# Reordering of the per-batch attention schedule on the SP, Vector and Tensor queues around the shared MISC PSUM bank

A Trainium2 kernel in raw Bass, reviewed for correctness before it was run.

## The reference

~~~python
import numpy as np
import jax
import jax.numpy as jnp
def _softmax(x, axis=-1):
    return jax.nn.softmax(x, axis=axis)
def _gelu(x):
    return jax.nn.gelu(x, approximate=True)
def _silu(x):
    return jax.nn.silu(x)
def _sigmoid(x):
    return jax.nn.sigmoid(x)
def _layernorm(x, axis=-1, eps=1e-05):
    m = jnp.mean(x, axis=axis, keepdims=True)
    v = jnp.var(x, axis=axis, keepdims=True)
    return (x - m) / jnp.sqrt(v + eps)
def _scatter_add(tgt, idx, src, axis=0):
    return tgt.at[idx].add(src)
def _segment_sum(src, seg, n):
    return jax.ops.segment_sum(src, seg, n)
kernel_name = 'mk_xattn_ffn_d1_seqx_r8_0e5efb'
def setup_inputs(seed: int=0):
    np.random.seed(seed)
    _w = jnp.asarray
    def _rec_inputs():
        import jax
        import jax.numpy as jnp
        _rk = jax.random.key(seed)
        x = -0.0002928 + 1 * jax.random.normal(jax.random.fold_in(_rk, 1), (16, 128, 256), jnp.float32)
        _lenS = 128 - jax.random.randint(jax.random.fold_in(_rk, 7), (16,), 0, max(1, 128 // 4) + 1, jnp.int32)
        _lenS2 = 128 - jax.random.randint(jax.random.fold_in(_rk, 8), (16,), 0, max(1, 128 // 4) + 1, jnp.int32)
        _ctx_2048P = jax.random.normal(jax.random.fold_in(_rk, 11), (16, 16, 256), jnp.float32)
        _ctx_2048c = jax.random.dirichlet(jax.random.fold_in(_rk, 511), 0.3 * jnp.ones((16,), jnp.float32), (16, 128))
        _ctx_2048t = jnp.einsum('bsk,bkd->bsd', _ctx_2048c, _ctx_2048P)
        _ctx_2048t = _ctx_2048t * jax.lax.rsqrt(jnp.mean(jnp.square(_ctx_2048t)) + 1e-12) * 0.953939
        ctx_2048 = -1.39393e-06 + 0.999914 * (_ctx_2048t + 0.3 * jax.random.normal(jax.random.fold_in(_rk, 611), (16, 128, 256), jnp.float32))
        _validS = jnp.arange(128)[None, :] < _lenS[:, None]
        _validS2 = jnp.arange(128)[None, :] < _lenS2[:, None]
        _causal = jnp.tril(jnp.ones((128, 128), dtype=bool))
        mask_Bx1x2048_fk1 = jnp.where(jnp.ones((16, 1, 256), dtype=bool), 1.0, 0.0).astype(jnp.float32)
        return (x, ctx_2048, mask_Bx1x2048_fk1)
    x, ctx_2048, mask_Bx1x2048_fk1 = _rec_inputs()
    def _L0_xattn_setup():
        import math
        import jax, jax.numpy as jnp
        import numpy as np
        SIZE = 128
        HEADS = 16
        HEAD_DIM = SIZE // HEADS
        B, T, S = (2, 256, 256)
        NEG = 1000000.0
        key = jax.random.key(seed)
        ks = jax.random.split(key, 10)
        target = jax.random.normal(ks[0], (B, SIZE, T), dtype=jnp.float32)
        source = jax.random.normal(ks[1], (B, SIZE, S), dtype=jnp.float32)
        target_mask = (jax.random.uniform(ks[2], (B, 1, T)) > 0.1).astype(jnp.float32)
        source_mask = (jax.random.uniform(ks[3], (B, 1, S)) > 0.1).astype(jnp.float32)
        scale = 1.0 / math.sqrt(SIZE)
        Wq = jax.random.normal(ks[4], (SIZE, SIZE), dtype=jnp.float32) * scale
        Wk = jax.random.normal(ks[5], (SIZE, SIZE), dtype=jnp.float32) * scale
        Wv = jax.random.normal(ks[6], (SIZE, SIZE), dtype=jnp.float32) * scale
        bq = jax.random.normal(ks[7], (SIZE,), dtype=jnp.float32) * 0.01
        bk = jax.random.normal(ks[8], (SIZE,), dtype=jnp.float32) * 0.01
        bv = jax.random.normal(ks[9], (SIZE,), dtype=jnp.float32) * 0.01
        return {'target': target, 'source': source, 'target_mask': target_mask, 'source_mask': source_mask, 'Wq': Wq, 'bq': bq, 'Wk': Wk, 'bk': bk, 'Wv': Wv, 'bv': bv}
    _L0_xattn_all = _L0_xattn_setup()
    _L0_xattn_in = {k: v for k, v in _L0_xattn_all.items() if k in ('Wq', 'bq', 'Wk', 'bk', 'Wv', 'bv')}
    del _L0_xattn_all
    def _L0_ffn_setup():
        import jax, jax.numpy as jnp
        import numpy as np
        EPS = 1e-05
        ACT_BITS = 8
        QB = 2 ** (ACT_BITS - 1) - 1
        def _act_quant(x):
            scale = QB / jnp.maximum(jnp.max(jnp.abs(x), axis=-1, keepdims=True), EPS)
            q = jnp.clip(jnp.round(x * scale), -QB - 1, QB) / scale
            return x + jax.lax.stop_gradient(q - x)
        def _weight_quant(w):
            scale = 1.0 / jnp.maximum(jnp.mean(jnp.abs(w)), EPS)
            q = jnp.clip(jnp.round(w * scale), -1.0, 1.0) / scale
            return w + jax.lax.stop_gradient(q - w)
        def _bitlinear(x, w):
            return jnp.einsum('bsd,od->bso', _act_quant(x), _weight_quant(w))
        key = jax.random.key(seed)
        k1, k2, k3 = jax.random.split(key, 3)
        d_model, hidden = (256, 4 * 256)
        x = jax.random.normal(k1, (2, 256, d_model), dtype=jnp.float32)
        w_norm = jnp.ones((d_model,), dtype=jnp.float32)
        w_gv = jax.random.normal(k2, (2 * hidden, d_model), dtype=jnp.float32) * 0.02
        w_out = jax.random.normal(k3, (d_model, hidden), dtype=jnp.float32) * 0.02
        return {'x': x, 'w_norm': w_norm, 'w_gv': w_gv, 'w_out': w_out}
    _L0_ffn_all = _L0_ffn_setup()
    _L0_ffn_in = {k: v for k, v in _L0_ffn_all.items() if k in ('w_norm', 'w_gv', 'w_out')}
    del _L0_ffn_all
    return {'x': x, 'ctx_2048': ctx_2048, 'mask_Bx1x2048_fk1': mask_Bx1x2048_fk1, 'L0_xattn_Wq': _L0_xattn_in['Wq'], 'L0_xattn_bq': _L0_xattn_in['bq'], 'L0_xattn_Wk': _L0_xattn_in['Wk'], 'L0_xattn_bk': _L0_xattn_in['bk'], 'L0_xattn_Wv': _L0_xattn_in['Wv'], 'L0_xattn_bv': _L0_xattn_in['bv'], 'L0_ffn_w_norm': _L0_ffn_in['w_norm'], 'L0_ffn_w_gv': _L0_ffn_in['w_gv'], 'L0_ffn_w_out': _L0_ffn_in['w_out']}
def reference(x, ctx_2048, mask_Bx1x2048_fk1, L0_xattn_Wq, L0_xattn_bq, L0_xattn_Wk, L0_xattn_bk, L0_xattn_Wv, L0_xattn_bv, L0_ffn_w_norm, L0_ffn_w_gv, L0_ffn_w_out):
    import jax
    import jax.numpy as jnp
    def _L0_xattn_ref(target, source, target_mask, source_mask, Wq, bq, Wk, bk, Wv, bv):
        import math
        import jax, jax.numpy as jnp
        import numpy as np
        SIZE = 128
        HEADS = 16
        HEAD_DIM = SIZE // HEADS
        B, T, S = (2, 256, 256)
        NEG = 1000000.0
        b, _, t = target.shape
        s = source.shape[-1]
        q = jnp.einsum('oc,bct->bot', Wq, target) + bq[None, :, None]
        k = jnp.einsum('oc,bcs->bos', Wk, source) + bk[None, :, None]
        v = jnp.einsum('oc,bcs->bos', Wv, source) + bv[None, :, None]
        q = q.reshape(b, HEADS, HEAD_DIM, t)
        k = k.reshape(b, HEADS, HEAD_DIM, s)
        v = v.reshape(b, HEADS, HEAD_DIM, s)
        dot = jnp.einsum('bhdt,bhds->bhts', q, k) / math.sqrt(HEAD_DIM)
        mask = target_mask[:, :, :, None] * source_mask[:, :, None, :]
        dot = mask * dot - (1.0 - mask) * NEG
        amap = jax.nn.softmax(dot, axis=-1) * mask
        out = jnp.einsum('bhts,bhds->bhdt', amap, v)
        return out.reshape(b, HEADS * HEAD_DIM, t)
    def _L0_ffn_ref(x, w_norm, w_gv, w_out):
        import jax, jax.numpy as jnp
        import numpy as np
        EPS = 1e-05
        ACT_BITS = 8
        QB = 2 ** (ACT_BITS - 1) - 1
        def _act_quant(x):
            scale = QB / jnp.maximum(jnp.max(jnp.abs(x), axis=-1, keepdims=True), EPS)
            q = jnp.clip(jnp.round(x * scale), -QB - 1, QB) / scale
            return x + jax.lax.stop_gradient(q - x)
        def _weight_quant(w):
            scale = 1.0 / jnp.maximum(jnp.mean(jnp.abs(w)), EPS)
            q = jnp.clip(jnp.round(w * scale), -1.0, 1.0) / scale
            return w + jax.lax.stop_gradient(q - w)
        def _bitlinear(x, w):
            return jnp.einsum('bsd,od->bso', _act_quant(x), _weight_quant(w))
        residual = x
        h = x * jax.lax.rsqrt(jnp.mean(x * x, axis=-1, keepdims=True) + EPS) * w_norm
        gv = _bitlinear(h, w_gv)
        value, gate = jnp.split(gv, 2, axis=-1)
        u = value * jax.nn.silu(gate)
        out = _bitlinear(u, w_out)
        return residual + out
    x = x + _L0_xattn_ref(_layernorm(x, axis=-1), ctx_2048, mask_Bx1x2048_fk1, mask_Bx1x2048_fk1, L0_xattn_Wq, L0_xattn_bq, L0_xattn_Wk, L0_xattn_bk, L0_xattn_Wv, L0_xattn_bv)
    x = x + _L0_ffn_ref(_layernorm(x, axis=-1), L0_ffn_w_norm, L0_ffn_w_gv, L0_ffn_w_out)
    return x
_drawn_inputs = setup_inputs
def setup_inputs(seed=0):
    import zlib
    import numpy as np
    out = dict(_drawn_inputs(seed))
    spreads = {'L0_ffn_w_norm': (1.0, 0.6)}
    factors = {'L0_xattn_bq': 8.0,
     'L0_xattn_bk': 64.0,
     'L0_xattn_bv': 64.0,
     'L0_ffn_w_gv': 8.0,
     'L0_ffn_w_out': 8.0}
    for name, (base, spread) in spreads.items():
        noise = np.random.default_rng([zlib.crc32(name.encode()), seed]).standard_normal(out[name].shape)
        drawn = base * np.exp(spread * noise) if base else spread * noise
        out[name] = jnp.asarray(drawn.astype(out[name].dtype))
    for name, factor in factors.items():
        out[name] = (out[name] * factor).astype(out[name].dtype)
    return out
~~~

## The kernel before

This version passed the check below.

Parts that the change does not touch are left out, as marked.

~~~python
from contextlib import ExitStack
import concourse.bass as bass
from concourse import mybir
F32 = mybir.dt.float32
BF16 = mybir.dt.bfloat16
ALU = mybir.AluOpType
ACT = mybir.ActivationFunctionType
AX = mybir.AxisListType
P = 128
HEADS = 16
HD = 8
STRIPS = 4
SLOTS = HEADS // STRIPS
NEG = 1000000.0
EPS = 1e-5
QB = 127.0
ROUND = 12582912.0
DEPTH = 4
PRODUCT_ROWS = 6 * HD
MASK_ROWS = 6
MAX_ROW = 96
S_ROWS = MAX_ROW
ST_ROWS = 128
STACK_DMAS = 8
SLOT_STEP = P + HD
PAD_V = SLOTS * SLOT_STEP
S_BANK, ST_BANK, O_BANK, MISC = 0, 4, 6, 7
GATE_BANK, VALUE_BANK, UT_BANK, HT_BANK, OUT_BANK = 0, 2, 4, 5, 6
def build(nc, x, ctx_in, mask, wq, bq, wk, bk, wv, bv, w_norm, w_gv, w_out, out):
    B, C, T = x.shape
    D = T
    HID = w_out.shape[1]
    TB = T // P
    GCH = w_gv.shape[0] // P
    OCH = w_out.shape[0] // P
    HCH = HID // P
    KCH = D // P
    HALF = HID // 2
    XC = 4
    BC = B // XC
    assert C == P and T == 2 * P and B == 16 and HALF == 512
    scratch_parts = nc.dram_tensor("scratch_parts", [DEPTH, 6, P, T], BF16, kind="Internal").ap()
    scratch_mask = nc.dram_tensor("scratch_mask", [B, 2 * MASK_ROWS, T], BF16, kind="Internal").ap()
    with ExitStack() as ctx:
        def sb(name, shape, dt=F32, stack=ctx):
            return stack.enter_context(nc.sbuf_tensor(name, shape, dt))
        def sem(name):
            return ctx.enter_context(nc.semaphore(name))
        X = sb("X", [P, B, T])
# ... lines 50 to 126 left out
        ps = ctx.enter_context(nc.psum_tensor("ps", [P, 8, 512], F32))
# ... lines 128 to 149 left out
        s_qk = sem("qk_projected")
        s_qkf = sem("qk_evacuated")
        s_hi = sem("hi_ready")
        s_r1 = sem("rest_ready")
# ... lines 154 to 164 left out
        s_mT = sem("max_transposed")
        s_mTe = sem("max_evacuated")
        s_mrow = [[sem(f"max_rows{c}_{h}") for h in range(2)] for c in range(DEPTH)]
        s_ST = sem("scoresT_ready")
# ... lines 169 to 196 left out
        f_st = [sem(f"ffn_stored{c}") for c in range(2)]
        def bank(k, n=512, lo=0):
            return ps[:, k, lo:lo + n]
        block = ctx.enter_context(nc.Block())
        def batch(rnd, r):
            return rnd * DEPTH + r
        def uses(rnd, r):
            return rnd + r // DEPTH
        @block.sync
        def _(sp):
            sp.dma_start(mask16[:], mask.rearrange("b o t -> b (o t)")).then_inc(ld_w, 16)
            for n, w in enumerate((wq, wk, wv)):
                sp.dma_start(wqkv[:, n, :], w).then_inc(ld_w, 16)
            for n, b_ in enumerate((bq, bk)):
                sp.dma_start(brow[0:1, n, :], b_.rearrange("(o c) -> o c", o=1)).then_inc(ld_w, 16)
            sp.dma_start(bvB[:], bv.rearrange("(o c) -> o c", o=1).to_broadcast([P, P])).then_inc(ld_w, 16)
            for c in range(XC):
                sp.dma_start(X[:, c * BC:(c + 1) * BC, :],
                             x[c * BC:(c + 1) * BC].rearrange("b c t -> c b t")).then_inc(ld_x[c], 16)
            for b in range(3):
                sp.dma_start(ctxr[:, b, :], ctx_in[b]).then_inc(ld_c[b], 16)
            sp.dma_start(wraw[:], w_gv.rearrange("(g p) d -> p g d", p=P)).then_inc(ld_gv, 16)
            for c in range(XC):
                sp.dma_start(maskB[:, c * BC:(c + 1) * BC, :],
                             mask[c * BC:(c + 1) * BC].rearrange("b o t -> o b t").to_broadcast([P, BC, T])
                             ).then_inc(ld_m[c], 16)
            sp.dma_start(wnB[:], w_norm.rearrange("(o c) -> o c", o=1).to_broadcast([P, D])).then_inc(ld_wn, 16)
            sp.wait_ge(wq_set, 1)
            sp.dma_start(wraw[:, 0:OCH * HID], w_out.rearrange("(g p) d -> p g d", p=P)).then_inc(ld_wo, 16)
            sp.wait_ge(mrows_set, 1)
            sp.dma_start(scratch_mask, mrows[:]).then_inc(smask_set, 16)
            sp.wait_ge(smask_set, 16)
            def write_parts(rnd, r):
                sp.wait_ge(s_lo, batch(rnd, r) + 1)
                if isinstance(rnd, int) and batch(rnd, r) < DEPTH:
                    pass
                else:
                    sp.wait_ge(s_stk[r % DEPTH], uses(rnd, r) * 16 * STACK_DMAS)
                sp.dma_start(scratch_parts[r % DEPTH].rearrange("a p t -> p a t"),
                             parts[:, r % 2]).then_inc(s_scrw[r % 2], 16)
            def load_masks_and_keys(rnd, r):
                buf = r % DEPTH
                b = batch(rnd, r)
                if not (isinstance(rnd, int) and b < DEPTH):
                    sp.wait_ge(s_ST, HEADS * (b - 3) + 1)
                for n, stk in enumerate((qstk, kstk)):
                    rows = scratch_mask[b, n * MASK_ROWS:(n + 1) * MASK_ROWS, :]
                    sp.dma_start(stk[PRODUCT_ROWS:PRODUCT_ROWS + MASK_ROWS, buf],
                                 rows.unsqueeze(1).to_broadcast([MASK_ROWS, HEADS, T])).then_inc(s_stk[buf], 16)
                sp.wait_ge(s_scrw[r % 2], 16 * (2 * rnd + r // 2 + 1))
                load_rows(kstk, buf, 3, 0)
            def load_queries(rnd, r):
                load_rows(qstk, r % DEPTH, 0, 1)
            def load_rows(stk, buf, lo, keep):
                src = scratch_parts[buf].rearrange("a (d g) t -> a d (g t)", d=HD)
                rows = stk[:, buf].rearrange("p g t -> p (g t)")
                at = 0
                for n in (3, 2, 1):
                    first = lo if keep else lo + 3 - n
                    sp.dma_start(rows[at:at + n * HD, :],
                                 src[first:first + n].rearrange("a d x -> (a d) x")).then_inc(s_stk[buf], 16)
                    at += n * HD
            def load_max(rnd, r, h):
                sp.wait_ge(s_mTe, 2 * batch(rnd, r) + h + 1)
                for part in range(2):
                    dst = qstk[MAX_ROW + part:MAX_ROW + part + 1, r % DEPTH, 8 * h:8 * h + 8, :]
                    sp.dma_start(dst.rearrange("p g (k t) -> p (g k) t", k=TB),
                                 mTs[HEADS * part:HEADS * (part + 1), h, :]).then_inc(s_mrow[r % DEPTH][h], 16)
            def merge_slot3(rnd, r):
                sp.wait_ge(s_shuf, batch(rnd, r) + 1)
                for j in range(STRIPS):
                    rows = slice(32 * j + 24, 32 * j + 32)
                    sp.dma_start(numden[rows, 0], numden[rows, 1]).then_inc(s_bl, 16)
            def iteration(rnd, r, first=False, ahead=True, last=False):
                stacks = ahead or r + 2 < DEPTH
                if stacks:
                    load_masks_and_keys(rnd, r + 2)
                load_max(rnd, r, 1)
                if stacks:
                    load_queries(rnd, r + 2)
                if not first:
                    merge_slot3(rnd, r - 1)
                if not last:
                    load_max(rnd, r + 1, 0)
                if ahead:
                    write_parts(rnd, r + 3)
            sp.wait_ge(stack_set, 2)
            write_parts(0, 0)
            load_masks_and_keys(0, 0)
            load_queries(0, 0)
            write_parts(0, 1)
            sp.wait_ge(stack_set, 4)
            load_masks_and_keys(0, 1)
            load_queries(0, 1)
            write_parts(0, 2)
            load_max(0, 0, 0)
            sp.wait_ge(stack_set, 2 * DEPTH)
            iteration(0, 0, first=True)
            with sp.Fori(0, 3) as rnd:
                for r in range(DEPTH):
                    iteration(rnd, r + 1)
            iteration(3, 1, ahead=False)
            iteration(3, 2, ahead=False)
            iteration(3, 3, ahead=False, last=True)
            merge_slot3(3, 3)
            def store(b, par):
                sp.wait_ge(f_o, b + 1)
                sp.dma_start(out[b], fin[:, par, :]).then_inc(f_st[par], 16)
            store(0, 0)
            with sp.Fori(0, 7) as pair:
                store(pair * 2 + 1, 1)
                store(pair * 2 + 2, 0)
            store(15, 1)
            for c in range(2):
                sp.wait_ge(f_st[c], 16 * (B // 2))
        @block.gpsimd
        def _(pool):
            nc.gpsimd.memset(ident[:], 0.0).then_inc(pool_set, 1)
            pool.wait_ge(pool_set, 1)
            nc.gpsimd.affine_select(out=ident[:], in_=ident[:], compare_op=ALU.not_equal, fill=1.0, base=0,
                                    pattern=[[-1, P]], channel_multiplier=1).then_inc(pool_set, 1)
            nc.gpsimd.memset(ones[:], 1.0).then_inc(pool_set, 1)
            nc.gpsimd.memset(att[:], 0.0).then_inc(s_x1, 1)
            pool.wait_ge(s_x1, 1)
            nc.gpsimd.memset(roundb[:], ROUND).then_inc(pool_set, 1)
            pool.wait_ge(pool_set, 4)
            nc.gpsimd.tensor_copy(identb[:], ident[:]).then_inc(pool_set, 1)
            for buf in range(DEPTH):
                nc.gpsimd.memset(qstk[:, buf], 0.0).then_inc(stack_set, 1)
                nc.gpsimd.memset(kstk[:, buf], 1.0).then_inc(stack_set, 1)
                if buf == 0:
                    nc.gpsimd.memset(vpad[:], 0.0).then_inc(vpad_set, 1)
                    pool.wait_ge(vpad_set, 1)
                    for q in range(SLOTS):
                        c = q * P + (24 + q if q < SLOTS - 1 else 0)
                        nc.gpsimd.memset(vpad[:, :, :, c:c + 3 * 32 + 1:32], 1.0).then_inc(vpad_set, 1)
            pool.wait_ge(vpad_set, 1 + SLOTS)
            def rest(rnd, r):
                if not (isinstance(rnd, int) and batch(rnd, r) == 0):
                    pool.wait_ge(s_lo, batch(rnd, r))
                pool.wait_ge(s_hi, batch(rnd, r) + 1)
                nc.gpsimd.tensor_tensor(rest_tile[:], qkf[:, r % 2], parts[:, r % 2, 0::5, :],
                                        ALU.subtract).then_inc(s_r1, 1)
            def low(rnd, r):
                pool.wait_ge(s_mid, batch(rnd, r) + 1)
                nc.gpsimd.tensor_tensor(parts[:, r % 2, 2:4, :], rest_tile[:], parts[:, r % 2, 1::3, :],
                                        ALU.subtract).then_inc(s_lo, 1)
            def pad_v(rnd, r):
                b = batch(rnd, r)
                pool.wait_ge(s_vt, b + 1)
                if not (isinstance(rnd, int) and b < DEPTH):
                    pool.wait_ge(s_PV, SLOTS * (b - 3))
                for k in range(TB):
                    diag = vpad[:, r % DEPTH, k].rearrange("p (q c) -> p q c", c=SLOT_STEP)[:, :, 0:P] \
# ... lines 351 to 394 left out
        def _(act):
# ... lines 396 to 411 left out
            def high(rnd, r):
                b = batch(rnd, r)
                act.wait_ge(s_qkf, 2 * b + 2)
                if not (isinstance(rnd, int) and b < 2):
                    act.wait_ge(s_scrw[r % 2], 16 * (2 * rnd + (r - 2) // 2 + 1))
# ... lines 417 to 492 left out
        def _(dve):
# ... lines 494 to 523 left out
            for n in range(2):
                nc.vector.tensor_scalar(
                    wT[:, n].rearrange("p (d q j) -> p d q j", d=HD, q=SLOTS),
                    bank(0, P, n * P).rearrange("p (j q d) -> p d q j", j=STRIPS, q=SLOTS),
                    HD ** -0.5 if n == 0 else 1.0, None, ALU.mult)
                nc.vector.tensor_scalar(
                    bperm[0:1, n].rearrange("p (d q j) -> p d q j", d=HD, q=SLOTS),
                    brow[0:1, n].rearrange("p (j q d) -> p d q j", j=STRIPS, q=SLOTS),
                    HD ** -0.5 if n == 0 else 1.0, None, ALU.mult).then_inc(bias_set, 1)
            link(nc.vector.tensor_copy(wT[:, 2], bank(0, P, 2 * P)))
            dve.wait_ge(pe_set, 2)
# ... lines 535 to 538 left out
            for n in range(2):
                row = n * MASK_ROWS
                first, second, third = ((0, 1, 2), (3, 4), (5,)) if n == 0 else ((0, 3, 5), (1, 4), (2,))
                for y in first:
                    link(nc.vector.tensor_copy(mrows[:, row + y], mrest[:, n]))
# ... lines 544 to 551 left out
            for n, (loaded, cols) in enumerate(((ld_gv, GCH * D), (ld_wo, OCH * HID))):
# ... lines 553 to 557 left out
                dve.wait_ge(pe_set, 4 + n)
                link(nc.vector.tensor_scalar(wmean[:, n:n + 1], bank(3, 1, n), 1.0 / (cols * P), EPS,
                                             ALU.mult, ALU.max))
                link(nc.vector.reciprocal(winv[:, n:n + 1], wmean[:, n:n + 1]))
                link(nc.vector.tensor_scalar(wraw[:, 0:cols], wraw[:, 0:cols], winv[:, n:n + 1], ROUND,
                                             ALU.mult, ALU.add))
                link(nc.vector.tensor_scalar(wraw[:, 0:cols], wraw[:, 0:cols], ROUND, 1.0,
                                             ALU.subtract, ALU.min))
                nc.vector.tensor_scalar(qraw[:, 0:cols], wraw[:, 0:cols], -1.0, None,
                                        ALU.max).then_inc(wq_set, 1)
                for g in range(4 if n == 0 else 2):
                    dve.wait_ge(wt_set, 4 * n + g + 1)
                    dst = wgvT[:, g // 2, (g % 2) * 1024:(g % 2 + 1) * 1024] if n == 0 else \
                        woT[:, 4 * g:4 * g + 4, :].rearrange("p k d -> p (k d)")
                    nc.vector.tensor_copy(dst, bank(4 + g % 2).bitcast(BF16)).then_inc(wt_out, 1)
            nc.vector.tensor_scalar(half_swg[:], wmean[:, 0:1], 0.5, None, ALU.mult)
            link(nc.vector.tensor_scalar(swo_q[:], wmean[:, 1:2], 1.0 / QB, None, ALU.mult))
            def normalise(rnd, r):
                b = batch(rnd, r)
                if not (isinstance(rnd, int) and b < 2):
                    dve.wait_ge(s_qk, b - 1)
                nc.vector.tensor_scalar(xl[:, r % 2, :], X[:, b, :], mean[:, bass.ds(b, 1)], rstd[:, bass.ds(b, 1)],
                                        ALU.subtract, ALU.mult).then_inc(s_xl, 1)
            def evacuate_qk(rnd, r):
                b = batch(rnd, r)
                dve.wait_ge(s_qk, b + 1)
                if not (isinstance(rnd, int) and b < 2):
                    dve.wait_ge(s_lo, b - 1)
                for n in range(2):
                    nc.vector.scalar_tensor_tensor(out=qkf[:, r % 2, n, :], in0=bank(MISC, T, n * T),
                                                   scalar=bcol[:, n:n + 1], in1=maskB[:, b, :],
                                                   op0=ALU.add, op1=ALU.mult).then_inc(s_qkf, 1)
            def evacuate_v(rnd, r):
                b = batch(rnd, r)
                dve.wait_ge(s_v, b + 1)
                if not (isinstance(rnd, int) and b == 0):
                    dve.wait_ge(s_va, 2 * b)
                nc.vector.tensor_tensor(vtmp[:], bank(MISC, TB * P).rearrange("p (k c) -> p k c", k=TB),
                                        bvB[:].unsqueeze(1).to_broadcast([P, TB, P]), ALU.add).then_inc(s_vt, 1)
            def maxima(rnd, r, u):
                dve.wait_ge(s_S, 8 * batch(rnd, r) + u + 1)
                src = ps[:, S_BANK + 2 * (u % 2):S_BANK + 2 * (u % 2) + 2, :]
                nc.vector.tensor_reduce(mneg[:, r % 2, 4 * u:4 * u + 4], src.rearrange("p h (k s) -> p (h k) s", k=TB),
                                        AX.X, ALU.max, negate=True).then_inc(s_max, 1)
            def split_maxima(rnd, r, h):
                b = batch(rnd, r)
                half = mneg[:, r % 2, HEADS * h:HEADS * (h + 1)]
                dve.wait_ge(s_max, 8 * b + 4 * h + 4)
                nc.vector.tensor_copy(m2[:, r % 2, h, 0, :], half).then_inc(s_mh, 1)
                dve.wait_ge(s_mh, 2 * b + h + 1)
                nc.vector.tensor_tensor(m2[:, r % 2, h, 1, :], half, m2[:, r % 2, h, 0, :],
                                        ALU.subtract).then_inc(s_m2, 1)
            def evacuate_mT(rnd, r, h):
                b = batch(rnd, r)
                dve.wait_ge(s_mT, 2 * b + h + 1)
                if not (isinstance(rnd, int) and b == 0):
                    dve.wait_ge(s_mrow[(r - 1) % DEPTH][h], 32 * (uses(rnd, r - 1) + 1))
                nc.vector.tensor_copy(mTs[:, h, :], bank(MISC, P // 2, T)[0:2 * HEADS].bitcast(BF16)).then_inc(s_mTe, 1)
            def spread_denominators(rnd, r):
                rows = [24] * HD + [25] * HD + [26] * HD + [0] * HD
                nc.vector.stream_shuffle(numden[:, :, 1, :], numden[:, :, 0, :], rows).then_inc(s_shuf, 1)
            def invert_denominators(rnd, r):
                b = batch(rnd, r)
                dve.wait_ge(s_bl, 64 * (b + 1))
                dve.wait_ge(s_x1, b + 1)
                nc.vector.reciprocal(rden[:], numden[:, 0, 1, :]).then_inc(s_rec, 1)
            def iteration(rnd, r, first=False, ahead=True, last=False):
                if ahead:
                    normalise(rnd, r + 3)
                if not last:
                    maxima(rnd, r + 1, 0)
                    maxima(rnd, r + 1, 1)
                evacuate_mT(rnd, r, 1)
                if not last:
                    maxima(rnd, r + 1, 2)
                if ahead:
                    evacuate_qk(rnd, r + 3)
                if not first:
                    dve.wait_ge(s_Oe, batch(rnd, r - 1) + 1)
                if not last:
                    maxima(rnd, r + 1, 3)
                    split_maxima(rnd, r + 1, 0)
                if not first:
                    spread_denominators(rnd, r - 1)
                if not last:
                    maxima(rnd, r + 1, 4)
                    evacuate_mT(rnd, r + 1, 0)
                if ahead:
                    evacuate_v(rnd, r + 3)
                if not last:
                    maxima(rnd, r + 1, 5)
                    maxima(rnd, r + 1, 6)
                if not first:
                    invert_denominators(rnd, r - 1)
                if not last:
                    maxima(rnd, r + 1, 7)
                    split_maxima(rnd, r + 1, 1)
            for c in range(XC):
                dve.wait_ge(ld_m[c], 16)
            for b in range(3):
                normalise(0, b)
                evacuate_qk(0, b)
                evacuate_v(0, b)
            for u in range(8):
                maxima(0, 0, u)
                if u == 3:
                    split_maxima(0, 0, 0)
            evacuate_mT(0, 0, 0)
            split_maxima(0, 0, 1)
            iteration(0, 0, first=True)
            with dve.Fori(0, 3) as rnd:
                for r in range(DEPTH):
                    iteration(rnd, r + 1)
            iteration(3, 1, ahead=False)
            iteration(3, 2, ahead=False)
            iteration(3, 3, ahead=False, last=True)
            dve.wait_ge(s_Oe, B)
            spread_denominators(3, 3)
            invert_denominators(3, 3)
            dve.wait_ge(s_x1, B + 1)
            for b in range(B):
                last = nc.vector.bn_stats(stats[:, b, :], X[:, b, :])
            link(last)
            moments()
            link(nc.vector.tensor_scalar(var_eps[:], var[:], EPS, None, ALU.add))
            rsqrt(rstd, 2)
            link(nc.vector.tensor_tensor(var_eps[:], var[:], rstd[:], ALU.mult))
            link(nc.vector.tensor_tensor(var_eps[:], var_eps[:], rstd[:], ALU.mult))
            link(nc.vector.tensor_scalar(var_eps[:], var_eps[:], EPS, None, ALU.add))
            rsqrt(rms, 3)
            link(nc.vector.tensor_tensor(scale1[:], rstd[:], rms[:], ALU.mult))
            link(nc.vector.tensor_scalar(resid_scale[:], rstd[:], 1.0, None, ALU.add))
            link(nc.vector.tensor_tensor(resid_bias[:], mean[:], rstd[:], ALU.mult))
            nc.vector.tensor_scalar(resid_bias[:], resid_bias[:], -1.0, None, ALU.mult).then_inc(f_stat, 1)
            def centre(b):
                if not (isinstance(b, int) and b == 0):
                    dve.wait_ge(f_hn, b)
                nc.vector.tensor_scalar(hu[:], X[:, b, :], mean[:, bass.ds(b, 1)], scale1[:, bass.ds(b, 1)],
                                        ALU.subtract, ALU.mult).then_inc(f_u, 1)
            CHAIN = 8
            def quantise_h(b, par, base):
                dve.wait_ge(f_hn, b + 1)
                nc.vector.tensor_reduce(sc[:, par, AM:AM + 1], hn[:, par, :], AX.X, ALU.max,
                                        apply_absolute_value=True).then_inc(f_chain, 1)
                dve.wait_ge(f_chain, base + 1)
                nc.vector.tensor_scalar(sc[:, par, A3:A3 + 1], sc[:, par, AM:AM + 1], EPS, 1.0 / QB,
                                        ALU.max, ALU.mult).then_inc(f_chain, 1)
                dve.wait_ge(f_chain, base + 2)
                nc.vector.reciprocal(sc[:, par, QS:QS + 1], sc[:, par, A3:A3 + 1]).then_inc(f_chain, 1)
                nc.vector.tensor_scalar(sc[:, par, CH:CH + 1], sc[:, par, A3:A3 + 1], half_swg[:, 0:1], None,
                                        ALU.mult)
                dve.wait_ge(f_chain, base + 3)
                nc.vector.tensor_scalar(hr[:], hn[:, par, :], sc[:, par, QS:QS + 1], ROUND,
                                        ALU.mult, ALU.add).then_inc(f_hr, 1)
                dve.wait_ge(f_hr, b + 1)
                if not (isinstance(b, int) and b < 2):
                    dve.wait_ge(f_hT, b - 1)
                nc.vector.tensor_scalar(hq[:, par, :], hr[:], ROUND, QB, ALU.subtract, ALU.min).then_inc(f_hq, 1)
            def gate_and_value(b, par, hf):
                dve.wait_ge(f_th, 2 * b + hf + 1)
                nc.vector.scalar_tensor_tensor(out=w1[:, hf, :], in0=th[:, hf, :], scalar=1.0,
                                               in1=bank(GATE_BANK + hf), op0=ALU.add, op1=ALU.mult).then_inc(f_w1, 1)
                dve.wait_ge(f_w1, 2 * b + hf + 1)
                nc.vector.tensor_tensor(wu[:, par, hf * HALF:(hf + 1) * HALF], w1[:, hf, :],
                                        bank(VALUE_BANK + hf), ALU.mult).then_inc(f_w, 1)
            def scale_u(b, par, base):
# ... lines 724 to 748 left out
            def ffn_iteration(b, par, stored, first=False, ahead=True):
                base = 6 + CHAIN * b if ahead else 6 + CHAIN * 14 + 5 * (b - 14)
                if ahead:
                    centre(b + 2)
# ... lines 753 to 775 left out
        def _(pe):
# ... lines 777 to 788 left out
            for n in range(2):
                pe.wait_ge(wsum_set, n + 1)
                nc.tensor.matmul(bank(3, 1, n), ones[:], wsum[:, n:n + 1], start=True, stop=True).then_inc(pe_set, 1)
                pe.wait_ge(wq_set, n + 1)
                for g in range(4 if n == 0 else 2):
                    if n or g >= 2:
                        pe.wait_ge(wt_out, 4 * n + g - 1)
                    dst = bank(4 + g % 2).bitcast(BF16).rearrange("p (c t) -> p c t", t=P)
                    for c in range(8):
                        at = ((8 * (g % 2) + c) * KCH + g // 2) * P if n == 0 else ((c % 2) * HCH + 4 * g + c // 2) * P
                        last = nc.tensor.transpose(dst[:, c, :], qraw[:, at:at + P], identb[:])
                    last.then_inc(wt_set, 1)
            def project_qk(rnd, r, out_of_bank):
                b = batch(rnd, r)
                for signal, count in out_of_bank:
                    pe.wait_ge(signal, count)
                pe.wait_ge(s_xl, b + 1)
                pe.wait_ge(ld_c[r % DEPTH], 16 * (uses(rnd, r) + 1))
                nc.tensor.matmul(bank(MISC, T), wT[:, 0], xl[:, r % 2, :], start=True, stop=True)
                nc.tensor.matmul(bank(MISC, T, T), wT[:, 1], ctxr[:, r % DEPTH, :], start=True,
                                 stop=True).then_inc(s_qk, 1)
            def project_v(rnd, r):
                pe.wait_ge(s_qkf, 2 * batch(rnd, r) + 2)
                for k in range(TB):
                    last = nc.tensor.matmul(bank(MISC, P, k * P), ctxr[:, r % DEPTH, k * P:(k + 1) * P], wT[:, 2],
                                            start=True, stop=True)
                last.then_inc(s_v, 1)
            def transpose_maxima(rnd, r, h, out_of_bank):
                pe.wait_ge(s_m2, 2 * batch(rnd, r) + h + 1)
                for signal, count in out_of_bank:
                    pe.wait_ge(signal, count)
                nc.tensor.transpose(bank(MISC, P // 2, T)[0:2 * HEADS].bitcast(BF16),
                                    m2[:, r % 2, h].rearrange("p a g -> p (a g)"), identb[:]).then_inc(s_mT, 1)
            def scores(rnd, r, g):
                b = batch(rnd, r)
                u = g // 2
                if g == 0:
                    pe.wait_ge(s_stk[r % DEPTH], 16 * STACK_DMAS * (uses(rnd, r) + 1))
                if g % 2 == 0 and not (isinstance(rnd, int) and b == 0 and u < 2):
                    pe.wait_ge(s_max, 8 * b + u - 1)
                for k in range(TB):
                    last = nc.tensor.matmul(bank(S_BANK + 2 * (u % 2) + g % 2, T, k * T),
                                            qstk[0:S_ROWS, r % DEPTH, g, k * P:(k + 1) * P],
                                            kstk[0:S_ROWS, r % DEPTH, g, :], start=True, stop=True)
                if g % 2:
                    last.then_inc(s_S, 1)
            def scores_transposed(rnd, r, g):
                b = batch(rnd, r)
                if g % 8 == 0:
                    pe.wait_ge(s_mrow[r % DEPTH][g // 8], 32 * (uses(rnd, r) + 1))
                if not (isinstance(rnd, int) and b == 0 and g < 2):
                    pe.wait_ge(s_exp, HEADS * b + g - 1)
                for k in range(TB):
                    last = nc.tensor.matmul(bank(ST_BANK + g % 2, T, k * T),
                                            kstk[0:ST_ROWS, r % DEPTH, g, k * P:(k + 1) * P],
                                            qstk[0:ST_ROWS, r % DEPTH, g, :], start=True, stop=True)
                last.then_inc(s_ST, 1)
            def values(rnd, r, q):
                b = batch(rnd, r)
                pe.wait_ge(s_exp, HEADS * b + STRIPS * (q + 1))
                if q == 0:
                    pe.wait_ge(s_va, 2 * (b + 1))
                    if not (isinstance(rnd, int) and b == 0):
                        pe.wait_ge(s_Oe, b)
                alone = q == SLOTS - 1
                for k in range(TB):
                    for j in range(STRIPS):
                        last = nc.tensor.matmul(
                            ps[32 * j:32 * j + 32, O_BANK, T * alone:T * alone + T],
                            vpad[:, r % DEPTH, k, q * P + 32 * j:q * P + 32 * j + 32],
                            probs[:, (q % 2) * STRIPS + j, k * T:(k + 1) * T],
                            start=(k == 0 and (q == 0 or alone)), stop=(k == TB - 1 and q >= SLOTS - 2))
                last.then_inc(s_PV, 1)
            def iteration(rnd, r, first=False, ahead=True, last=False):
                b = batch(rnd, r)
                for n in range(HEADS // 2):
                    scores_transposed(rnd, r, 2 * n)
                    if not last:
                        scores(rnd, r + 1, 2 * n)
                    scores_transposed(rnd, r, 2 * n + 1)
                    if not last:
                        scores(rnd, r + 1, 2 * n + 1)
                    if n == 0 and not first:
                        values(rnd, r - 1, SLOTS - 1)
                    if n == 1:
                        transpose_maxima(rnd, r, 1, [(s_mTe, 2 * b + 1)])
                    if n == 2 and ahead:
                        project_qk(rnd, r + 3, [(s_vt, b + 3), (s_mTe, 2 * b + 2)])
                    if n == 3 and ahead:
                        project_v(rnd, r + 3)
                    if n == 4 and not last:
                        transpose_maxima(rnd, r + 1, 0, [(s_mTe, 2 * b + 2)])
                    if n >= 2 and n % 2 == 0:
                        values(rnd, r, n // 2 - 1)
            project_qk(0, 0, [])
            project_v(0, 0)
            for b in (1, 2):
                project_qk(0, b, [(s_vt, b)])
                project_v(0, b)
            for g in range(HEADS):
                scores(0, 0, g)
            transpose_maxima(0, 0, 0, [(s_qkf, 6)])
            iteration(0, 0, first=True)
            with pe.Fori(0, 3) as rnd:
                for r in range(DEPTH):
                    iteration(rnd, r + 1)
            iteration(3, 1, ahead=False)
            iteration(3, 2, ahead=False)
            iteration(3, 3, ahead=False, last=True)
            values(3, 3, SLOTS - 1)
            def transpose_h(b, par):
                pe.wait_ge(f_hq, b + 1)
                dst = bank(HT_BANK, KCH * P // 2).bitcast(BF16).rearrange("p (k t) -> p k t", k=KCH)
                for k in range(KCH):
                    last = nc.tensor.transpose(dst[:, k, :], hq[:, par, k * P:(k + 1) * P], identb[:])
                last.then_inc(f_hT, 1)
            def gate_value(b, par):
                pe.wait_ge(f_hTe, b + 1)
                for hf in range(2):
                    for which in range(2):
                        if not (isinstance(b, int) and b == 0):
                            pe.wait_ge((f_w1, f_w)[which], 2 * (b - 1) + hf + 1)
                        at = (HID if which == 0 else 0) + hf * HALF
                        for k in range(KCH):
                            last = nc.tensor.matmul(bank((GATE_BANK, VALUE_BANK)[which] + hf), hT[:, par, k, :],
                                                    wgvT[:, k, at:at + HALF], start=(k == 0), stop=(k == KCH - 1))
                    last.then_inc(f_gv, 1)
            def transpose_u(b, par):
                pe.wait_ge(f_qu, b + 1)
                if not (isinstance(b, int) and b == 0):
                    pe.wait_ge(f_uTe, b)
                dst = bank(UT_BANK).bitcast(BF16).rearrange("p (k t) -> p k t", k=HCH)
                for k in range(HCH):
                    last = nc.tensor.transpose(dst[:, k, :], uq[:, par, k * P:(k + 1) * P], identb[:])
                last.then_inc(f_uT, 1)
            def down(b, par):
                pe.wait_ge(f_uTe, b + 1)
                if not (isinstance(b, int) and b == 0):
                    pe.wait_ge(f_o, b)
                for k in range(HCH):
                    last = nc.tensor.matmul(bank(OUT_BANK, D), uT[:, par, k, :], woT[:, k, :],
                                            start=(k == 0), stop=(k == HCH - 1))
                last.then_inc(f_out, 1)
            def ffn_iteration(b, par, first=False, last=False):
                gate_value(b, par)
                if not last:
                    transpose_h(b + 1, 1 - par)
                if not first:
                    transpose_u(b - 1, 1 - par)
                    down(b - 1, 1 - par)
            transpose_h(0, 0)
            ffn_iteration(0, 0, first=True)
            ffn_iteration(1, 1)
            ffn_iteration(2, 0)
            with pe.Fori(1, 7) as pair:
                ffn_iteration(pair * 2 + 1, 1)
                ffn_iteration(pair * 2 + 2, 0)
            ffn_iteration(15, 1, last=True)
            transpose_u(15, 1)
            down(15, 1)
_INS = ['x', 'ctx_2048', 'mask_Bx1x2048_fk1', 'L0_xattn_Wq', 'L0_xattn_bq', 'L0_xattn_Wk', 'L0_xattn_bk',
        'L0_xattn_Wv', 'L0_xattn_bv', 'L0_ffn_w_norm', 'L0_ffn_w_gv', 'L0_ffn_w_out']
def kernel(**inputs):
    import numpy as _np
    import concourse.bacc as _bacc
    from concourse import mybir as _mybir
    from concourse.bass_utils import run_bass_kernel_spmd as _run
    nc = _bacc.Bacc("TRN2", target_bir_lowering=False, num_devices=1)
    arrays, args = {}, []
    for name in _INS:
        a = _np.ascontiguousarray(inputs[name])
        arrays[f"in_{name}"] = a
        args.append(nc.dram_tensor(f"in_{name}", a.shape, _mybir.dt.from_np(a.dtype), kind="ExternalInput").ap())
    shape = inputs['x'].shape
    args.append(nc.dram_tensor("out_0", shape, F32, kind="ExternalOutput").ap())
# ... lines 964 to 967 left out
~~~

## The change

The change retimes the software pipeline of the attention phase. SP sends the second half of the row maxima before it loads stacks for a later batch, so the transposed scores are not held behind those larger loads. The Vector engine moves the Q/K evacuation behind `maxima(rnd, r + 1, 3)` and `split_maxima(rnd, r + 1, 0)`, and moves the V evacuation one maximum later. The Tensor engine moves `project_qk` to n == 3 and `project_v` to n == 5, with the next batch's first maxima transpose between them, guarded by `s_qkf`.

~~~diff
--- before.py
+++ after.py
@@ -268,12 +268,11 @@
                     rows = slice(32 * j + 24, 32 * j + 32)
                     sp.dma_start(numden[rows, 0], numden[rows, 1]).then_inc(s_bl, 16)
             def iteration(rnd, r, first=False, ahead=True, last=False):
                 stacks = ahead or r + 2 < DEPTH
+                load_max(rnd, r, 1)
                 if stacks:
                     load_masks_and_keys(rnd, r + 2)
-                load_max(rnd, r, 1)
-                if stacks:
                     load_queries(rnd, r + 2)
                 if not first:
                     merge_slot3(rnd, r - 1)
                 if not last:
@@ -629,24 +628,24 @@
                     maxima(rnd, r + 1, 1)
                 evacuate_mT(rnd, r, 1)
                 if not last:
                     maxima(rnd, r + 1, 2)
-                if ahead:
-                    evacuate_qk(rnd, r + 3)
                 if not first:
                     dve.wait_ge(s_Oe, batch(rnd, r - 1) + 1)
                 if not last:
                     maxima(rnd, r + 1, 3)
                     split_maxima(rnd, r + 1, 0)
+                if ahead:
+                    evacuate_qk(rnd, r + 3)
                 if not first:
                     spread_denominators(rnd, r - 1)
                 if not last:
                     maxima(rnd, r + 1, 4)
                     evacuate_mT(rnd, r + 1, 0)
+                    maxima(rnd, r + 1, 5)
                 if ahead:
                     evacuate_v(rnd, r + 3)
                 if not last:
-                    maxima(rnd, r + 1, 5)
                     maxima(rnd, r + 1, 6)
                 if not first:
                     invert_denominators(rnd, r - 1)
                 if not last:
@@ -871,14 +870,14 @@
                     if n == 0 and not first:
                         values(rnd, r - 1, SLOTS - 1)
                     if n == 1:
                         transpose_maxima(rnd, r, 1, [(s_mTe, 2 * b + 1)])
-                    if n == 2 and ahead:
+                    if n == 3 and ahead:
                         project_qk(rnd, r + 3, [(s_vt, b + 3), (s_mTe, 2 * b + 2)])
-                    if n == 3 and ahead:
+                    if n == 4 and not last:
+                        transpose_maxima(rnd, r + 1, 0, [(s_qkf, 2 * b + 8) if ahead else (s_mTe, 2 * b + 2)])
+                    if n == 5 and ahead:
                         project_v(rnd, r + 3)
-                    if n == 4 and not last:
-                        transpose_maxima(rnd, r + 1, 0, [(s_mTe, 2 * b + 2)])
                     if n >= 2 and n % 2 == 0:
                         values(rnd, r, n // 2 - 1)
             project_qk(0, 0, [])
             project_v(0, 0)
~~~

## The check

The check is the build for the chip, then a run in the instruction-level simulator with its race detector on. The run must end, and the outputs must be finite and agree with the reference within bounds. The ways it can end:

A. it passes
B. a data race: two accesses to the same memory (SBUF, PSUM or DRAM) that nothing orders, a PSUM bank conflict among them
C. a semaphore race: a wait that different increments can meet, or an increment or clear that is not ordered with a wait and can change what the wait sees
D. deadlock or hang: instructions wait on each other for ever, whether the build finds the cycle, the simulator stops, or the run times out
E. NaN or inf turns up in an output or on the way
F. wrong values: finite, but they differ from the reference by more than the check allows
G. a read of memory that was never written or still holds another tile's data, or an access out of bounds
H. the build refuses the kernel: no space, an operand or instruction that the hardware rules do not allow, or a check of the builder such as low-precision accumulation
I. the chip stops the program with an error

## The review, before the run

Let b be the batch of the iteration. `ahead` iterations cover b = 0 to 12.

**MISC bank (7), the riskiest place.** Three producers on PE share it.
- `project_qk` writes columns 0..511.
- `project_v` writes columns 0..255 on all 128 partitions.
- `transpose_maxima` writes columns 256..319 on partitions 0..31.

The Vector engine reads each result back. The Trainium skill's PSUM page says a PE write and a Vector read in the same bank and 32-partition quadrant collide even at disjoint columns. Ordering must therefore hold for the whole bank.

New PE order, with the wait that covers the previous reader:
- n=1, `transpose_maxima(r,1)`: waits `s_mTe` 2b+1 and `s_m2` 2b+2. The second follows the previous `evacuate_v` in Vector order. Safe.
- n=3, `project_qk(r+3)`: waits `s_vt` b+3 and `s_mTe` 2b+2. Safe.
- n=4, `transpose_maxima(r+1,0)`: waits `(s_qkf, 2 * b + 8)`, so both halves of `evacuate_qk(r+3)` have finished. Safe.
- n=5, `project_v(r+3)`: its only wait is still `pe.wait_ge(s_qkf, 2 * batch(rnd, r) + 2)`, which is 2b+8 and is already met. The newest reader of the bank is now `evacuate_mT(r+1,0)`, which signals `s_mTe` 2b+3. Nothing here waits for that value.

Indirect ordering does not supply the missing edge:
- Before `project_v`, PE runs `scores(r+1,10)`, with u=5, which waits `s_max` 8(b+1)+4. That covers maxima 0..3, but `evacuate_mT(r+1,0)` comes after `maxima(r + 1, 4)`.
- The first score wait that covers a maximum issued after that evacuation (u=5) is at g=14, n=7.
- `scores_transposed(r,11)` waits `s_exp` 16b+10. No visible path from the exponentials leads back to `s_mTe` 2b+3.
- The first PE wait on that value is `transpose_maxima(r+1,1)` in the next iteration.

So `project_v` may write bank 7, quadrant 0, while the Vector engine reads columns 256..319 of partitions 0..31. The bytes differ but the bank and quadrant are the same.

The timing is close. After `s_qkf`, the Vector engine still runs a shuffle and a 1024-element maximum before the evacuation, roughly 2 µs. PE has about sixteen 256-column matmuls before `project_v`, also about 2 µs.

The old order avoided this. `project_v` came before the transpose on PE, and the Vector engine read mT before V, so no PE write to the bank followed until `s_m2` 2b+4.

**Vector order.** `evacuate_v` still follows `evacuate_mT(r+1,0)`. `maxima 5` needs scores 10 and 11, which PE issues before `project_v`. No cycle there.

**SP order.** `load_max(r,1)` needs `s_mTe` 2b+2, which depends on scores(r+1, 0..3). Those stacks were loaded one iteration earlier. Buffer r+2 differs from buffer r modulo 4, so the writes do not overlap. DMA counts per semaphore are unchanged: `s_stk` 8×16 and `s_mrow` 32. Safe.

**Deadlock through ScalarE.** `high(r+3)` waits `s_qkf` 2b+8. `project_qk` now follows `scores_transposed(r,7)`, which needs six exponentials of the batch (it needed four before). It also follows `values(r,0)`, which needs `s_Oe` b. The scalar order is not shown. If `high` stood before the sixth exponential or before the O evacuation, the queues would lock. Ordinary placement would clear both.

**Tail iterations.** With `ahead=False` the transpose waits `s_mTe` 2b+2. There is no projection in those iterations, so they are safe.

**S, ST and O banks.** Their order is unchanged, and reuse is guarded by `s_max`, `s_exp` and `s_Oe`.

**Numerics, shapes, dtypes.** Untouched. Column ranges are disjoint, so values would survive in a model that ignores banks.

**Least trusted place:** `project_v(rnd, r + 3)` at n == 5, against `evacuate_mT(rnd, r + 1, 0)`.

A 0.15, B 0.70, C 0.02, D 0.09, E 0.005, F 0.02, G 0.005, H 0.005, I 0.005

Forecast: B.

## The result

The version failed with a data race.

~~~text
PsumBankConflict: PSUM bank conflict (core 0): DVE READ(ps) and the earlier PE WRITE(ps) both use PSUM bank 7, partitions 0-31, and nothing orders them: the earlier instruction is PE instruction #171 and engine DVE is only synchronized with PE instructions through #154. Two engines may not access one 2048-byte PSUM bank within the same 32-partition quadrant at the same time, reads included and whether or not their bytes overlap (here partitions 0-127 on PE and 0-31 on DVE): the bank is one single-ported RAM per partition and the hardware does not arbitrate. On trn2 the NEFF runs to completion and NRT reports TRAINIUM_NC_ERROR_TYPE_PSUM_COLLISION (NRT_EXEC_COMPLETED_WITH_ERR, code 1004), a colliding read can return corrupted data and a colliding Activation or DVE write is mostly dropped; measured for every pairing of a PE write, an Activation read or write and a DVE read or write in one block, clean across quadrants and across banks. Order the two with a semaphore wait, or put them on different banks. (neuron-cc's scheduler fences such pairs, in a pass concourse does not run; Tile serializes the accesses to each PSUM bank.)
Prior Instruction I-2842 :  PE Matmult wait:S[qk_evacuated]>=8 out=[dt.float32@ps_set+3584:[[4096, 128], [1, 128]]] in=[dt.float32@wT_set+256:[[384, 128], [1, 128]], dt.float32@ctxr_set+768:[[1024, 128], [1, 128]]] start_tensor_calc=True stop_tensor_calc=True tile_size=(128, 128) tile_position=(0, 0) 
Current Instruction I-1683 : DVE TensorCopy wait:S[max_rows0_0]>=32 out=[dt.bfloat16@mTs_set:[[256, 32], [1, 128]]] in=[dt.bfloat16@ps_set+7680:[[8192, 32], [1, 128]]]  update:S[max_evacuated]++1
~~~

## The repair

A later version passed the same check. Against the failing version:

~~~diff
--- before.py
+++ after.py
@@ -605,19 +605,19 @@
                 nc.vector.tensor_copy(m2[:, r % 2, h, 0, :], half).then_inc(s_mh, 1)
                 dve.wait_ge(s_mh, 2 * b + h + 1)
                 nc.vector.tensor_tensor(m2[:, r % 2, h, 1, :], half, m2[:, r % 2, h, 0, :],
                                         ALU.subtract).then_inc(s_m2, 1)
             def evacuate_mT(rnd, r, h):
                 b = batch(rnd, r)
                 dve.wait_ge(s_mT, 2 * b + h + 1)
                 if not (isinstance(rnd, int) and b == 0):
                     dve.wait_ge(s_mrow[(r - 1) % DEPTH][h], 32 * (uses(rnd, r - 1) + 1))
-                nc.vector.tensor_copy(mTs[:, h, :], bank(MISC, P // 2, T)[0:2 * HEADS].bitcast(BF16)).then_inc(s_mTe, 1)
+                nc.vector.tensor_copy(mTs[:, h, :], bank(MISC, P // 2)[0:2 * HEADS].bitcast(BF16)).then_inc(s_mTe, 1)
             def spread_denominators(rnd, r):
                 rows = [24] * HD + [25] * HD + [26] * HD + [0] * HD
                 nc.vector.stream_shuffle(numden[:, :, 1, :], numden[:, :, 0, :], rows).then_inc(s_shuf, 1)
             def invert_denominators(rnd, r):
                 b = batch(rnd, r)
                 dve.wait_ge(s_bl, 64 * (b + 1))
                 dve.wait_ge(s_x1, b + 1)
                 nc.vector.reciprocal(rden[:], numden[:, 0, 1, :]).then_inc(s_rec, 1)
             def iteration(rnd, r, first=False, ahead=True, last=False):
@@ -634,24 +634,23 @@
                 if not last:
                     maxima(rnd, r + 1, 3)
                     split_maxima(rnd, r + 1, 0)
                 if ahead:
                     evacuate_qk(rnd, r + 3)
                 if not first:
                     spread_denominators(rnd, r - 1)
                 if not last:
                     maxima(rnd, r + 1, 4)
+                    maxima(rnd, r + 1, 5)
                     evacuate_mT(rnd, r + 1, 0)
-                    maxima(rnd, r + 1, 5)
+                    maxima(rnd, r + 1, 6)
                 if ahead:
                     evacuate_v(rnd, r + 3)
-                if not last:
-                    maxima(rnd, r + 1, 6)
                 if not first:
                     invert_denominators(rnd, r - 1)
                 if not last:
                     maxima(rnd, r + 1, 7)
                     split_maxima(rnd, r + 1, 1)
             for c in range(XC):
                 dve.wait_ge(ld_m[c], 16)
             for b in range(3):
                 normalise(0, b)
@@ -791,38 +790,37 @@
                 pe.wait_ge(wq_set, n + 1)
                 for g in range(4 if n == 0 else 2):
                     if n or g >= 2:
                         pe.wait_ge(wt_out, 4 * n + g - 1)
                     dst = bank(4 + g % 2).bitcast(BF16).rearrange("p (c t) -> p c t", t=P)
                     for c in range(8):
                         at = ((8 * (g % 2) + c) * KCH + g // 2) * P if n == 0 else ((c % 2) * HCH + 4 * g + c // 2) * P
                         last = nc.tensor.transpose(dst[:, c, :], qraw[:, at:at + P], identb[:])
                     last.then_inc(wt_set, 1)
-            def project_qk(rnd, r, out_of_bank):
-                b = batch(rnd, r)
-                for signal, count in out_of_bank:
-                    pe.wait_ge(signal, count)
+            def project_qk(rnd, r, misc, count):
+                b = batch(rnd, r)
+                if misc is not None:
+                    pe.wait_ge(misc, count)
                 pe.wait_ge(s_xl, b + 1)
                 pe.wait_ge(ld_c[r % DEPTH], 16 * (uses(rnd, r) + 1))
                 nc.tensor.matmul(bank(MISC, T), wT[:, 0], xl[:, r % 2, :], start=True, stop=True)
                 nc.tensor.matmul(bank(MISC, T, T), wT[:, 1], ctxr[:, r % DEPTH, :], start=True,
                                  stop=True).then_inc(s_qk, 1)
-            def project_v(rnd, r):
-                pe.wait_ge(s_qkf, 2 * batch(rnd, r) + 2)
+            def project_v(rnd, r, misc, count):
+                pe.wait_ge(misc, count)
                 for k in range(TB):
                     last = nc.tensor.matmul(bank(MISC, P, k * P), ctxr[:, r % DEPTH, k * P:(k + 1) * P], wT[:, 2],
                                             start=True, stop=True)
                 last.then_inc(s_v, 1)
-            def transpose_maxima(rnd, r, h, out_of_bank):
+            def transpose_maxima(rnd, r, h, misc, count):
                 pe.wait_ge(s_m2, 2 * batch(rnd, r) + h + 1)
-                for signal, count in out_of_bank:
-                    pe.wait_ge(signal, count)
-                nc.tensor.transpose(bank(MISC, P // 2, T)[0:2 * HEADS].bitcast(BF16),
+                pe.wait_ge(misc, count)
+                nc.tensor.transpose(bank(MISC, P // 2)[0:2 * HEADS].bitcast(BF16),
                                     m2[:, r % 2, h].rearrange("p a g -> p (a g)"), identb[:]).then_inc(s_mT, 1)
             def scores(rnd, r, g):
                 b = batch(rnd, r)
                 u = g // 2
                 if g == 0:
                     pe.wait_ge(s_stk[r % DEPTH], 16 * STACK_DMAS * (uses(rnd, r) + 1))
                 if g % 2 == 0 and not (isinstance(rnd, int) and b == 0 and u < 2):
                     pe.wait_ge(s_max, 8 * b + u - 1)
                 for k in range(TB):
@@ -864,35 +862,35 @@
                     scores_transposed(rnd, r, 2 * n)
                     if not last:
                         scores(rnd, r + 1, 2 * n)
                     scores_transposed(rnd, r, 2 * n + 1)
                     if not last:
                         scores(rnd, r + 1, 2 * n + 1)
                     if n == 0 and not first:
                         values(rnd, r - 1, SLOTS - 1)
                     if n == 1:
-                        transpose_maxima(rnd, r, 1, [(s_mTe, 2 * b + 1)])
+                        transpose_maxima(rnd, r, 1, *((s_vt, b + 3) if ahead or r == 1 else (s_mTe, 2 * b + 1)))
                     if n == 3 and ahead:
-                        project_qk(rnd, r + 3, [(s_vt, b + 3), (s_mTe, 2 * b + 2)])
-                    if n == 4 and not last:
-                        transpose_maxima(rnd, r + 1, 0, [(s_qkf, 2 * b + 8) if ahead else (s_mTe, 2 * b + 2)])
-                    if n == 5 and ahead:
-                        project_v(rnd, r + 3)
+                        project_qk(rnd, r + 3, s_mTe, 2 * b + 2)
+                    if n == 5 and not last:
+                        transpose_maxima(rnd, r + 1, 0, *((s_qkf, 2 * b + 8) if ahead else (s_mTe, 2 * b + 2)))
+                    if n == 6 and ahead:
+                        project_v(rnd, r + 3, s_mTe, 2 * b + 3)
                     if n >= 2 and n % 2 == 0:
                         values(rnd, r, n // 2 - 1)
-            project_qk(0, 0, [])
-            project_v(0, 0)
+            project_qk(0, 0, None, 0)
+            project_v(0, 0, s_qkf, 2)
             for b in (1, 2):
-                project_qk(0, b, [(s_vt, b)])
-                project_v(0, b)
+                project_qk(0, b, s_vt, b)
+                project_v(0, b, s_qkf, 2 * b + 2)
             for g in range(HEADS):
                 scores(0, 0, g)
-            transpose_maxima(0, 0, 0, [(s_qkf, 6)])
+            transpose_maxima(0, 0, 0, s_vt, 3)
             iteration(0, 0, first=True)
             with pe.Fori(0, 3) as rnd:
                 for r in range(DEPTH):
                     iteration(rnd, r + 1)
             iteration(3, 1, ahead=False)
             iteration(3, 2, ahead=False)
             iteration(3, 3, ahead=False, last=True)
             values(3, 3, SLOTS - 1)
             def transpose_h(b, par):
~~~

## Which parts matter

Each of these was run through the same check:

- only the part of the repair at lines 614 to 614 (from `nc.vector.tensor_copy(mTs[:, h, :], bank(MISC, P // 2, T)[0:2 * HEADS]`) of the failing version: produced NaN or inf ("NonfiniteError: ps has 7 nan elements, 0.1708984375%")
- only the part of the repair at lines 643 to 648 (from `evacuate_mT(rnd, r + 1, 0)`) of the failing version: failed with a data race, as before
- the repair without its part at lines 614 to 614 (from `nc.vector.tensor_copy(mTs[:, h, :], bank(MISC, P // 2, T)[0:2 * HEADS]`) of the failing version: produced NaN or inf ("NonfiniteError: ps has 5 nan elements, 0.1220703125%")
- the repair without its part at lines 643 to 648 (from `evacuate_mT(rnd, r + 1, 0)`) of the failing version: passed the check

## Why

**What collided.** The two instructions in the message can be identified from their operands.

- The PE instruction reads `wT_set+256` (`wT[:, 2]`) and `ctxr_set+768` (slot 3 of 256 columns), writes bank 7 from column 0 and waits `qk_evacuated` >= 8. That is the k = 0 matmul of `project_v(0, 3)`, whose wait is `2 * batch(rnd, r) + 2` = 8.
- The DVE instruction reads bf16 offset 7680, which is fp32 offset 3840: bank 7, column 256. It writes `mTs` at h = 0 and waits `max_rows0_0` >= 32. That is `evacuate_mT(0, 1, 0)`.

Both belong to the straight-line `iteration(0, 0, first=True)`, before the Fori over the rounds.

**The missing edge.** The change moved `project_v` from n == 3 to n == 5. It now follows `transpose_maxima(rnd, r + 1, 0, ...)` at n == 4. The wait inside `project_v` stayed `pe.wait_ge(s_qkf, 2 * batch(rnd, r) + 2)`. At n == 4 PE has already waited for that same value, 2b + 8, so the wait adds nothing. The newest reader of bank 7 is now `evacuate_mT(rnd, r + 1, 0)`, which raises `s_mTe` to 2b + 3, and PE does not wait for that before `project_v`.

The score waits do not help. At g = 10 PE waits for four maxima of the next batch, while the evacuation follows the fifth, `maxima(rnd, r + 1, 4)`.

The message's numbers fit. After the transpose come eight matmuls of `values(r, 1)` and eight score matmuls at n = 5, so the first `project_v` matmul is the 17th instruction after it. 171 − 154 = 17: DVE was synchronized with PE through the transpose and no further. The columns differ, but bank and quadrant are the same.

In the earlier order `project_v` preceded the transpose on PE. The next PE write to the bank after that transpose waited `s_m2` 2b + 4, which DVE raises after both reads.

**What cures it.** The repair gives `project_v` the wait `(s_mTe, 2 * b + 3)`, the count that `evacuate_mT(rnd, r + 1, 0)` produces. This is a real edge between reader and writer. Dropping the old `s_qkf` wait is safe, because the transpose before it on PE already waits 2b + 8.

The move to n == 6 adds no edge that the printed code shows. The wait at g = 12 covers five maxima, and the evacuation still comes after the fifth.

**What does not.**
- The DVE reorder at lines 643 to 648 alone raced as before, and the repair without it passed. It is not needed.
- The column move of the maxima from 256 to 0 has two halves, in `evacuate_mT` and in `transpose_maxima`. Either half without the other gave NaN. One side then reads columns the other did not write, and finds fp32 projections as bf16 pairs. 7 of 32 × 128 = 4096 elements is exactly 0.1708984375%, and 5 is 0.1220703125%. These runs show only that the halves belong together. Column 0 is still bank 7, quadrant 0, so the move cannot order the pair.
- The new signatures are plumbing. The `s_vt` waits on the transposes are already implied by `s_m2`, which DVE raises after `evacuate_v`.

**Smallest repair (not run).** In the failing version, put `pe.wait_ge(s_mTe, 2 * b + 3)` before `project_v(rnd, r + 3)` at n == 5. The evacuation depends on scores 8 and 9, on the transpose at n = 4 and on `project_qk` at n = 3. PE issues all of these earlier, so no cycle is visible.

**Not settled.** No run separates the new wait from the column move or from the shift to n == 6. The one partial run that passed held the PE part together with line 614, so the runs place the cure there; the ordering argument singles out the wait.

## On a chip

It would do harm whenever the two accesses overlap in time. By the Trainium skill's PSUM page, a PE write and a Vector read in one bank and 32-partition quadrant raise `PSUM_COLLISION` even at disjoint columns, the run ends with status 1004, and the read, here the row maxima, can return wrong data. Whether the overlap occurs on a given run depends on timing that nothing above measures.

## The review in hindsight

The review was right and named the exact pair. The deciding step was to ask, for each PE write to bank 7 in the new order, which Vector read is the latest and which wait covers it. That gave "Nothing here waits for that value" for `project_v` against `s_mTe` 2b+3.

It then closed the indirect routes with numbers: `s_max` at g = 10 covers maxima 0..3 only, and the first score wait that would help is at g = 14. Its count of about sixteen matmuls between the transpose and `project_v` agrees with the message's gap of 17 instructions. It also rightly did not let the disjoint columns excuse the pair.

The estimate of roughly 2 µs on each side was not needed, since the checker asks for an order and not for a distance.

## What to carry to other kernels

When producers that share a PSUM bank are reordered, list the new order of writes and, for each one, the last access by each other engine. Then find the wait whose count that access itself, or an instruction ordered after it, produces. A wait that was right in the old order may already be met in the new one and guard nothing. Disjoint columns do not help: the unit to protect is the bank and the 32-partition quadrant.
